# Latent transformer layers with context cross-attention, block self-attention and gated experts

A Trainium2 kernel in raw Bass, and a series of changes to it. Each change is traced through the code, then its result is given.

The kernel updates 256 latent rows in `X` by self-attention, expert layers and a cross-attention over 25088 context rows. The cross-attention runs as 784 chunks, each one context tile of 128 rows and one column of four heads: TensorE writes scores to banks 0 to 3, VectorE takes maxima and reciprocals, ScalarE the exponentials into `EE`, and `mix` adds each chunk into bank 6 or 7 with `VS`. Key and value projections for later tiles are issued between the chunks, and `LAST_ORDER` sets the order of the last 16. The finished heads are copied to `OT`, multiplied by `WO` into banks 4 and 5 and added to `X`.

## The inputs

The reference program's inputs, by name, type and shape:

~~~text
x: float32 [1, 256, 512]
ctx_1024: float32 [1, 25088, 512]
L0_xattn_W: float32 [512, 1024]
L0_xattn_b: float32 [512]
L0_attn_Wqkv: float32 [1536, 512]
L0_attn_bqkv: float32 [1536]
L0_attn_Wo: float32 [512, 512]
L0_attn_bo: float32 [512]
L0_ffn_gate_w: float32 [16, 512]
L0_ffn_gate_bias: float32 [16]
L0_ffn_w1: float32 [16, 384, 512]
L0_ffn_w2: float32 [16, 512, 384]
L0_ffn_w3: float32 [16, 384, 512]
L0_ffn_ws1: float32 [384, 512]
L0_ffn_ws2: float32 [512, 384]
L0_ffn_ws3: float32 [384, 512]
L1_xattn_Wq: float32 [512, 512]
L1_xattn_bq: float32 [512]
L1_xattn_Wk: float32 [512, 512]
L1_xattn_bk: float32 [512]
L1_xattn_Wv: float32 [512, 512]
L1_xattn_bv: float32 [512]
L1_xattn_Wo: float32 [512, 512]
L1_xattn_bo: float32 [512]
L1_attn_w_qkv: float32 [512, 1536]
L1_attn_b_qkv: float32 [1536]
L1_attn_w_o: float32 [512, 512]
L1_attn_b_o: float32 [512]
L1_ffn_gate_w: float32 [512, 8]
L1_ffn_gate_b: float32 [8]
L1_ffn_w1: float32 [8, 512, 2048]
L1_ffn_b1: float32 [8, 2048]
L1_ffn_w2: float32 [8, 2048, 512]
L1_ffn_b2: float32 [8, 512]
L1_ffn_ln_g: float32 [512]
L1_ffn_ln_b: float32 [512]
~~~

## The kernel

This version passes the check below. Parts that the changes do not touch are left out, as marked.

~~~python
from contextlib import ExitStack
import numpy as np
import concourse.bass as bass
from concourse import mybir
P = 128
F32 = mybir.dt.float32
F32R = mybir.dt.float32r
ALU = mybir.AluOpType
ACT = mybir.ActivationFunctionType
AX = mybir.AxisListType
D = 512
NC = 4
NCTX = 25088
GT = 256
NG = NCTX // GT
NT = NCTX // P
NCH = 4 * NT
NST = (NG - 2) // 3
NPAIR = NG // 2
CW = 2 * GT
H = 16
SCALE = float(1.0 / np.sqrt(np.float32(32.0)))
NEG = -1.0e30
C_L0Q, C_L0K, C_L1XQ, C_L1XK, C_L1AQ, C_L1AK = 0, 4, 8, 12, 16, 20
R_L0X, R_L0V, R_L0O, R_XV, R_XO, R_AV, R_AO = range(7)
BSLOT = [0, 1, 2, 3, 0, 1, 2]
NPC = 32
LATE_V = {753: [(128, 0)], 755: [(128, 1)], 757: [(128, 2)], 761: [(129, 0)], 763: [(129, 1)], 765: [(129, 2)], 767: [(130, 0)], 768: [(130, 1)], 769: [(130, 2)], 771: [(131, 0)], 773: [(131, 1)], 775: [(131, 2)]}
TURN_BANK = (4, 5, 0, 1)
TURN_ACT = (0, 1, 9, 11, 13, 15)
AHEAD = 2
V_FIRST = 9
K_PLAN = [((0, 1, 2), (3, 4)), ((5, 6), ()), ((7, 8), (9, 10, 11)), ((), ())]
V_PLAN = [([], []), ([(0, (0, 1))], [(0, (2, 3))]), ([], []), ([(1, (0, 1))], [(1, (2, 3))])]
MIX = 6
RING = 8
PASSES = ((0, 0), (0, 1), (1, 0))
UP_PASSES = ((0, 0), (1, 0), (0, 1))
SEMAPHORES = """
d_x d_bc d_wkv d_bi0 d_bi1 d_bi2 d_bi3 d_c0 d_c1 d_c2 d_c3 d_v0 d_v1 d_v2 d_v3 d_v4 d_v5 d_vkept
d_l0x d_wa d_wao d_f0 d_f1 d_g0 d_raw0 d_raw1 d_raw2 d_wx d_wo d_s0 d_s1 d_q d_u0 d_u1 d_u2 d_u3 d_wl
d_p0 d_p1 d_p2 d_ln d_b2 d_b1 d_out
dve_seq pool_seq const ln_var ln_rstd ln_xn turned xt_dve xt_act
wkv_hi wv_dve wv_pool wk_pool sums early_hi early_lo early_mm early_out p1_mm x_bias mean_rhs mean_mm x_mean
bq_scaled qk_mm qk_out av_mm av_out x_abias sc_mm sc_max sc_exp sc_rcp scaled turn_mm turn_dve turn_act amix_mm amix_out ao_mm x_attn
f0_xs f0_xs_act f0_hi f0_lo f0_plo f0_up f0_silu f0_mul f0_hhi f0_hlo f0_dn f0_acc gate_mm gate_sig gate_comb
ctx_hi ctx_lo kp_mm k_hi k_lo kr_out kr_hi kr_lo q_mm q_out q_split vp_mm v_out s_mm s_max s_exp s_rcp vs mix_mm ot xo_mm x_xo x_xbias
f1_xs f1_xs_act f1_hi f1_lo f1_plo f1_up f1_gelu f1_hhi f1_hlo f1_dn f1_acc g1_mm g1_sub g1_exp g1_comb g1_turn g1_pt b2_mm b2_out f1_half x_lnb y_out
""".split()
class Tally:
    def __init__(self, sem):
        self.sem, self.n = sem, 0
    def up(self, by=1):
        self.n += by
        return by
class Waits:
    def __init__(self, e, sems):
        self.e, self.sems, self.passed = e, sems, {}
    def wait_ge(self, name, value):
        if self.passed.get(name, 0) < value:
            self.passed[name] = value
            self.e.wait_ge(self.sems[name], value)
KEPT = range(2 * NST - 15, 2 * NST - 6)
LAST_Q = NST - 1
def ring_place(r):
    return r if r < KEPT.start else r - len(KEPT)
def cs_place(q):
    return 3 if q == LAST_Q else q % 3
def pair_v(n):
    return [2 * q + j for q in range(NST) for j in range(2) if (3 * q + 2) // 2 == n]
def v_tile(n):
    return 6 * (n // 4) + n % 4
def v_count(t):
    return 4 * (t // 6) + t % 6 + 1 if t % 6 < 4 else 0
LAST = NCH - 16
LAST_ORDER = [(j, c) for c in range(3) for j in range(3)] + [(3, c) for c in range(3)] + [(j, 3) for j in range(4)]
TAIL = NCH - 10
HEADS_OUT = ((0, 2), (2, 3), (3, 4))
HEADS_DONE = [LAST + LAST_ORDER.index((3, c1 - 1)) + 1 for c0, c1 in HEADS_OUT]
def chunk(k):
    if k < LAST:
        return 4 * (k // 16) + k % 4, k % 16 // 4
    j, c = LAST_ORDER[k - LAST]
    return NT - 4 + j, c
def v_free(t):
    return 16 * (t // 4 - 2) + 12 + t % 4 + 1
def d_v(t):
    return f"d_u{t % 2 + 2 * (t // 6 % 2)}", 16 * (t // 12 + 1)
def due_k(k):
    u = (k + AHEAD) // 4 + 4
    return u if u < 2 * NG else None
# ... lines 92 to 96 left out
def v_ends(k):
    return [n for step in range(2) for n, part, cs in due_v(k, step) if part == 2 and cs[-1] == NC - 1]
def turned_by(u, n):
    if n in TURN_ACT:
        return "turn_act", len(TURN_ACT) * u + TURN_ACT.index(n) + 1
    return "turn_dve", (16 - len(TURN_ACT)) * u + sum(m not in TURN_ACT for m in range(n + 1))
def lo0(x, m):
    return ("f0_plo", m + 1) if x == 0 and m < 2 else ("f0_lo", 3 * x + m - 1)
def lo1(n, h):
    return ("f1_plo", 2 * h + 2) if n == 0 else ("f1_lo", 4 * (n - 1) + 2 * h + 2)
def build(nc, a):
    ctx = ExitStack()
    with ctx:
        def sb(name, shape, dt=F32, over=None):
            return (over or ctx).enter_context(nc.sbuf_tensor(name, shape, dt))
        X = sb("X", [P, 2, D])
        XT = sb("XT", [P, NC, 256])
        BI = sb("BI", [P, 4, D])
        BC = sb("BC", [P, 24])
# ... lines 116 to 125 left out
        PB = ctx.enter_context(nc.psum_tensor("PB", [P, 8, 512], F32))
        vscr = nc.dram_tensor("v_scr", (2 * NST, P, D), F32, kind="Internal").ap()
        def bank(b, o=0, n=512):
            return PB[:, b, o:o + n]
        kv_life, ffn_life, life = ExitStack(), ExitStack(), ExitStack()
        WKV = sb("WKV", [P, 4, NC, D], F32R, kv_life)
        RAW = sb("RAW", [P, 3, NC * GT], over=kv_life)
        WF = sb("WF", [P, 2, 3, 1536], over=ffn_life)
        W0 = sb("W0", [P, 4096], over=life)
        AR = sb("AR", [P, 12288], over=life)
        early = ExitStack()
        CS = sb("CS", [P, 4, 2, NC, GT], F32R, early)
        early.close()
        WA = sb("WA", [P, 8192], over=life)
        life.close()
        life = ExitStack()
        WS = sb("WS", [P, 2, 3, 2, 1536], F32R, life)
        XS = sb("XS", [P, 2, NC, 256], F32R, life)
        HS = sb("HS", [P, 2, 3, 2, 256], F32R, life)
        HF = sb("HF", [P, 2, 3, 256], over=life)
# ... lines 146 to 150 left out
        OT = sb("OT", [P, NC, 256], over=late)
        WO = sb("WO", [P, NC, D], over=late)
        late.close()
        CTX = sb("CTX", [P, 2, 2, NC, CW], F32R, life)
        KHL = sb("KHL", [P, 2, 2, 2, CW], F32R, life)
        STK = sb("STK", [P, 2, 4, 2, CW], F32R, life)
        QS = sb("QS", [P, 4, NC, 256], F32R, life)
        V = sb("V", [P, 8, D], over=life)
        KR = sb("KR", [P, 2, CW], over=life)
        VS = sb("VS", [P, RING, P], over=life)
        q_life = ExitStack()
        sb("ee_front", [P, 4, 4, 256], over=q_life)
        QHL = sb("QHL", [P, 2, NC, 256], F32R, q_life)
        q_life.close()
        EE = sb("EE", [P, RING, 4, 256], over=life)
# ... lines 166 to 168 left out
        RW = sb("RW", [P, 3, 4096], over=ctx)
        WSA = sb("WSA", [P, 2, 2, 2048], F32R)
        AL = sb("AL", [P, 12288], over=life)
        life.close()
        WSB = sb("WSB", [P, 2, 2, 2048], F32R)
# ... lines 174 to 176 left out
        LN = sb("LN", [P, 2, D])
        MS = sb("MS", [P, 1024])
        ACC = sb("ACC", [P, 2, D])
        XNM = sb("XNM", [P, 2, D])
        S = {name: ctx.enter_context(nc.semaphore(name)) for name in SEMAPHORES}
        wraw = WF[:, 0].rearrange("p m f -> p (m f)")[:, 0:2048]
        VR = RAW[:, :, :].rearrange("p r f -> p (r f)").rearrange("p (r n) -> p r n", r=6)
        VKEPT = WF[:, 1].rearrange("p m f -> p (m f)").rearrange("p (r n) -> p r n", r=len(KEPT))
        def v_place(r):
            return VKEPT[:, r - KEPT.start] if r in KEPT else VR[:, ring_place(r) % 6]
# ... lines 187 to 189 left out
        SBC = AR[:, 10240:10752].rearrange("p (c i) -> p c i", c=NC)
        class Attention:
            def __init__(self, u, W, A, PT, cq, ck, rv, ro, d_w, mask, blocks, roll):
                NB = len(blocks)
# ... lines 194 to 209 left out
        WL = RW[:, 1:3, :].rearrange("p r f -> p (r f)")
# ... lines 211 to 216 left out
        XNF = AR[:, 6144:7168].rearrange("p (i n) -> p i n", i=2)
        XNX = EE[:, 2].rearrange("p s i -> p (s i)").rearrange("p (i n) -> p i n", i=2)
# ... lines 219 to 226 left out
        KBANK = (6, 7, 6, 3)
        VBANK = {1: 7, 2: 6}
        def k_done(g, part):
            return (("k_hi", "k_lo")[part], 2 * g + 2) if g < 2 else (("kr_hi", "kr_lo")[part], (1, 2)[part] * (2 * (g - 2) + 2))
# ... lines 231 to 244 left out
        def sync_program(e):
            w = Waits(e, S)
            def load_bias(r):
                s = BSLOT[r]
                e.dma_start(BI[:, s, :], a["brow"][r:r + 1, :].to_broadcast([P, D])).then_inc(S[f"d_bi{s}"], 16)
# ... lines 250 to 304 left out
            def load_ctx(g):
                if g >= 3:
                    w.wait_ge("ctx_lo", g - 2)
                e.dma_start(RAW[:, g % 3, :], a["ctx"][g]).then_inc(S[f"d_raw{g % 3}"], 16)
            for b in range(6):
# ... lines 310 to 318 left out
            def stack_k(g):
                if g >= 2:
                    w.wait_ge("s_mm", 16 * (g - 2) + 16)
                for part in range(2):
                    w.wait_ge(*k_done(g, part))
# ... lines 324 to 328 left out
            def fetch_v(t):
                if t >= 8:
                    w.wait_ge("vs", v_free(t))
                r = 2 * (t // 6) + t % 2
                e.dma_start(V[:, t % 8, :], vscr[r]).then_inc(S[d_v(t)[0]], 16)
            stack_k(0)
            w.wait_ge("q_split", 1)
            for s in range(3):
                stack_q(e, s, range(4))
# ... lines 338 to 354 left out
            w.wait_ge("d_s1", 256 * NPAIR)
            e.dma_start(WO[:, :, :], a["l1x"][:, 2048:4096].rearrange("p (c n) -> p c n", c=NC)).then_inc(S["d_wo"], 16)
            w.wait_ge("vp_mm", v_count(NT - 1))
            e.dma_start(WL, a["l1a"]).then_inc(S["d_wl"], 16)
            load_piece(0)
# ... lines 360 to 365 left out
            load_piece(2)
            for n in range(3, NPC):
                load_piece(n)
            for i in range(2):
                w.wait_ge("y_out", i + 1)
                e.dma_start(a["out"][:, i, :], X[:, i, :]).then_inc(S["d_out"], 16)
            w.wait_ge("d_out", 32)
        def tensor_program(e):
            w = Waits(e, S)
            def idle_products(n, b):
                for _ in range(n):
                    e.matmul(bank(b, 0, 128), ident[:, :], ident[:, :], start=True, stop=True)
            def turn_x(u, b=0, idle=(0, 0), ib=5):
                w.wait_ge("const", 1)
                for i in range(2):
                    idle_products(idle[i], ib)
                    w.wait_ge("ln_xn", 2 * u + i + 1)
                    for c in range(NC):
                        m = e.transpose(bank(b + c // 2, 256 * (c % 2) + 128 * i, 128),
                                        xns[u][:, i, 128 * c:128 * c + 128], ident[:, :])
                        if i and c % 2:
                            m.then_inc(S["turned"], 1)
            def wait_xt(u):
                if u != 2 and u != 5:
                    w.wait_ge("xt_dve", (1, 2, 0, 3, 5)[u])
                w.wait_ge("xt_act", (1, 2, 4, 5, 7, 9)[u])
            def early_v(r, parts):
                q, j = r // 2, 128 * (r % 2)
                w.wait_ge("early_hi", q + 1)
                if r >= 3:
                    w.wait_ge("early_out", r - 2)
                for z in parts:
                    xh, wh = PASSES[z]
                    if wh:
                        w.wait_ge("wv_dve", 3)
                        w.wait_ge("wv_pool", 1)
                    if xh:
                        w.wait_ge("early_lo", q + 1)
                    for c in range(NC):
                        w.wait_ge("wkv_hi", c + 1)
                        m = e.matmul(bank(5 + r % 3), CS[:, cs_place(q), xh, c, j:j + 128], WKV[:, 2 + wh, c, :],
                                     start=(z == 0 and c == 0), stop=(z == 2 and c == 3))
                    if z == 2:
                        m.then_inc(S["early_mm"], 1)
# ... lines 410 to 418 left out
                for c in range(NC):
                    m = e.matmul(bank(2 + i), XT[:, c, 128 * i:128 * i + 128], w0[:, 0, c, :],
                                 start=(c == 0), stop=(c == NC - 1))
                m.then_inc(S["p1_mm"], 1)
            w.wait_ge("mean_rhs", 1)
            for c in range(NC):
                m = e.matmul(bank(4), SBC[:, c, :], w0[:, 1, c, :], start=(c == 0), stop=(c == NC - 1))
            m.then_inc(S["mean_mm"], 1)
            early_v(2 * LAST_Q, range(3))
            early_v(2 * LAST_Q + 1, range(2))
            def attention(A):
                u = A.u
                turn_x(1 + 3 * u, 0, (9 * u, 0), 3)
                if u == 0:
                    early_v(2 * LAST_Q + 1, (2,))
                else:
                    idle_products(2, 3)
                wait_xt(1 + 3 * u)
                w.wait_ge(A.d_w, 16)
                def project(c, qk):
                    z = 2 * c + qk
                    if z >= 2:
                        w.wait_ge("qk_out", 8 * u + z - 1)
                    elif u == 0:
                        w.wait_ge("early_out", 2 * LAST_Q + 1)
                    o = 512 * qk + 128 * c
                    for k in range(NC):
                        m = e.matmul(bank(6 + qk, 0, 256), A.wq[:, k, o:o + 128], XT[:, k, :],
                                     start=(k == 0), stop=(k == NC - 1))
                    m.then_inc(S["qk_mm"], 1)
                def values(i):
# ... lines 450 to 453 left out
                    m.then_inc(S["av_mm"], 1)
                def scores(c):
                    w.wait_ge("qk_out", 8 * u + 2 * c + 2)
                    if c:
                        w.wait_ge("sc_max", 3 * (4 * u + c - 1) + 1)
                    for i in range(2):
                        z0, nz = A.rng[i][0], len(A.rng[i])
                        j0 = A.blocks[z0][1]
                        for s in range(4):
                            r = slice(32 * s, 32 * s + 32)
                            m = e.matmul(bank(s, 128 * z0, 128 * nz), A.QT[r, c, 128 * i:128 * i + 128],
                                         A.KT[r, c, 128 * j0:128 * (j0 + nz)], start=True, stop=True)
                    m.then_inc(S["sc_mm"], 1)
                def turn(c, heads=range(4)):
                    for s in heads:
# ... lines 469 to 477 left out
                        m.then_inc(S["turn_mm"], 1)
                def mix(c):
                    for s in range(4):
                        w.wait_ge(*turned_by(u, 4 * c + s))
                    w.wait_ge("av_out", 2 * u + 2)
                    if c >= 2:
                        w.wait_ge("amix_out", 4 * u + c - 1)
                    for z, (i, j) in enumerate(A.blocks):
                        for s in range(4):
                            h = 4 * c + s
                            m = e.matmul(
                                PB[32 * s:32 * s + 32, 6 + c % 2, 128 * i:128 * i + 128],
                                A.V[:, j, 32 * h:32 * h + 32], A.PT[c % 2][:, s, 128 * z:128 * z + 128],
                                start=(z == A.rng[i][0]), stop=(z == A.rng[i][-1]), skip_group_check=True)
                    m.then_inc(S["amix_mm"], 1)
# ... lines 493 to 578 left out
            def project_k(u, kb=4, steps=range(3 * NC)):
                q, ch = u // 4, u % 4
                w.wait_ge("ctx_lo", 2 * q + 2)
                for n in steps:
                    z, c = n // NC, n % NC
# ... lines 584 to 586 left out
                    if n == 3 * NC - 1:
                        m.then_inc(S["kp_mm"], 1)
            def project_v(n, part, cs=range(NC)):
                t = v_tile(n)
                q, j = t // 4, 128 * (t % 4)
                if part == 0 and cs[0] == 0:
                    w.wait_ge("ctx_lo", t // 2 + 1)
                    if n == 1:
                        w.wait_ge("k_lo", 2)
                    elif n == 2:
                        w.wait_ge("k_lo", 3)
                    elif n:
                        w.wait_ge("v_out", n if n > 3 else 1)
                xh, wh = PASSES[part]
                for c in cs:
                    m = e.matmul(bank(VBANK.get(n, 5)), CTX[:, q % 2, xh, c, j:j + 128], WKV[:, 2 + wh, c, :],
                                 start=(part == 0 and c == 0), stop=(part == 2 and c == 3))
                if part == 2 and cs[-1] == NC - 1:
                    m.then_inc(S["vp_mm"], 1)
            def scores(k, half):
                t, c = chunk(k)
                g, j = 2 * (t // 4) + c // 2, 128 * (t % 4)
                w.wait_ge(f"d_s{g % 2}", 256 * (g // 2 + 1))
                if k >= 2:
                    w.wait_ge("s_exp", 2 * (k - 2) + half + 1)
                for s in (2 * half, 2 * half + 1):
                    m = e.matmul(bank(2 * (k % 2) + half, 256 * (s % 2), 256), STK[:, g % 2, s, c % 2, j:j + 128],
                                 QS[:, s, c, :], start=True, stop=True)
                m.then_inc(S["s_mm"], 1)
            def mix(k):
                t, c = chunk(k)
                b = k % RING
                w.wait_ge("vs", k + 1)
                if k >= HEADS_DONE[1]:
                    w.wait_ge("ot", 2)
                for s in range(4):
                    m = e.matmul(
                        PB[32 * s:32 * s + 32, 6 + c // 2, 256 * (c % 2):256 * (c % 2) + 256],
                        VS[:, b, 32 * s:32 * s + 32], EE[:, b, s, :],
                        start=(t == 0 and c % 2 == 0), stop=(t == NT - 1), skip_group_check=True)
                m.then_inc(S["mix_mm"], 1)
            for u in range(2):
                project_k(u, KBANK[u])
            turn_x(3)
            wait_xt(3)
            w.wait_ge("d_wx", 16)
            for c4 in range(NC):
                for c in range(NC):
                    m = e.matmul(bank(2 + c4, 0, 256), wqx[:, c, 128 * c4:128 * c4 + 128], XT[:, c, :],
                                 start=(c == 0), stop=(c == NC - 1))
                m.then_inc(S["q_mm"], 1)
            w.wait_ge("k_lo", 1)
            project_k(2, KBANK[2])
            w.wait_ge("q_out", 2)
            project_k(3, KBANK[3])
            w.wait_ge("q_split", 1)
            for m in range(V_FIRST):
                project_v(m // 3, m % 3)
            w.wait_ge("k_lo", 4)
            def project(k, step):
                u, steps = due_k(k), K_PLAN[(k + AHEAD) % 4][step]
                if u and steps:
                    if steps[0] == 0 and u > 4:
                        w.wait_ge("kr_out", u - 4)
                    project_k(u, steps=steps)
                for v in due_v(k, step):
                    project_v(*v)
            for k in range(-AHEAD, 0):
                for step in range(2):
                    project(k, step)
            w.wait_ge("d_q", 256)
            def project_heads(c, i):
                w.wait_ge("ot", max(c, 1))
                w.wait_ge("d_wo", 16)
                w.wait_ge("kr_out", 2 * NG - 4)
                w.wait_ge("v_out", v_count(NT - 1))
                m = e.matmul(bank(4 + i), OT[:, c, 128 * i:128 * i + 128], WO[:, c, :], start=(c == 0), stop=(c == NC - 1))
                if c == NC - 1:
                    m.then_inc(S["xo_mm"], 1)
            for k in range(TAIL):
                first, last = k % MIX == 0, k % MIX == MIX - 1
                scores(k, 0)
                if first:
                    scores(k, 1)
                project(k, 0)
                if last:
                    project(k, 1)
                if not first:
                    scores(k, 1)
                if not last:
                    project(k, 1)
                if k % MIX == MIX - 1:
                    for n in range(max(k - MIX - 1, 0), k - 1):
                        mix(n)
            for k in range(TAIL, NCH):
                scores(k, 0)
                project(k, 0)
                if k == NCH - 1:
                    project_heads(1, 0)
                scores(k, 1)
                project(k, 1)
                mix(k - 2)
                if k in (NCH - 3, NCH - 2):
                    project_heads(0, k - NCH + 3)
            project_heads(1, 1)
            for i in range(2):
                project_heads(2, i)
            for n in (NCH - 2, NCH - 1):
                mix(n)
            for i in range(2):
                project_heads(3, i)
            attention(attn[1])
            turn_x(5, 6, (0, 10))
            idle_products(2, 5)
            def up1(n):
                pc, f = n // 4, n % 4
                w.wait_ge("f1_hi", 4 * pc + 2)
                w.wait_ge("f1_xs", 1)
                w.wait_ge("f1_xs_act", 1)
                if n >= 4:
                    w.wait_ge("f1_gelu", n - 3)
                for z, (wh, xh) in enumerate(UP_PASSES):
                    if wh:
# ... lines 710 to 760 left out
        def scalar_program(e):
            w = Waits(e, S)
            def move_xt(u):
                w.wait_ge("turned", 2 * u + 2)
                e.activation(XT[:, 2:4, :], bank(1).rearrange("p (c i) -> p c i", c=2), ACT.Copy).then_inc(S["xt_act"], 1)
            w.wait_ge("d_wkv", 16)
            for c in range(NC):
                z = slice(512 * c, 512 * c + 512)
                e.activation(WKV[:, 2, c, :], wraw[:, z], ACT.Copy).then_inc(S["wkv_hi"], 1)
            for n in range(NPAIR):
                for r in pair_v(n)[0:2:2]:
# ... lines 772 to 775 left out
                    if 3 <= q < LAST_Q:
                        w.wait_ge("early_mm", 2 * (q - 3) + 2)
                    e.activation(CS[:, cs_place(q), 0].rearrange("p c j -> p (c j)"), src, ACT.Copy).then_inc(S["early_hi"], 1)
                if n in (12, 15, 18, 21):
                    c = (n - 12) // 3
                    if c == 0:
                        w.wait_ge("d_wkv", 32)
                    z = slice(512 * c, 512 * c + 512)
                    e.activation(WKV[:, 0, c, :], wraw[:, z], ACT.Copy).then_inc(S["wkv_hi"], 1)
                for r in pair_v(n - 5):
                    if r < KEPT.start:
# ... lines 787 to 790 left out
            def split0(x, m):
# ... lines 792 to 795 left out
                if x >= 2 and m == 2:
                    w.wait_ge("f0_dn", 2 * (x - 2) + 2)
                e.activation(WS[:, r, m, 0, :], WF[:, r, m, :], ACT.Copy).then_inc(S["f0_hi"], 1)
            def attention(A):
                u = A.u
                def project_out(c, qk):
                    w.wait_ge("qk_mm", 8 * u + 2 * c + qk + 1)
                    src = bank(6 + qk, 0, 256)
                    if qk:
                        m = e.activation(A.KT[:, c, :], src, ACT.Identity, bias=BC[:, A.ck + c:A.ck + c + 1])
                    else:
                        m = e.activation(A.QT[:, c, :], src, ACT.Identity, bias=bq[:, u, c:c + 1], scale=SCALE)
                    m.then_inc(S["qk_out"], 1)
                def exps(c):
                    w.wait_ge("sc_max", 3 * (4 * u + c) + 3)
                    for s in range(4):
                        for i in range(2):
                            z0, nz = A.rng[i][0], len(A.rng[i])
                            v = A.SM[:, c, s, 128 * z0:128 * (z0 + nz)]
                            m = e.activation(v, v, ACT.Exp, bias=nm_a[:, c, s, i:i + 1],
                                             accum_out=su_a[:, 4 * c + s, i:i + 1])
                    m.then_inc(S["sc_exp"], 1)
                def turned_out(n):
                    w.wait_ge("turn_mm", 16 * u + n + 1)
                    if n >= 8:
                        w.wait_ge("amix_mm", 4 * u + n // 4 - 1)
                    e.activation(A.PT[n // 4 % 2][:, n % 4, :], bank(TURN_BANK[n % 4], 0, A.W), ACT.Copy).then_inc(S["turn_act"], 1)
                w.wait_ge("d_bc", 16)
                w.wait_ge("bq_scaled", 1)
                for c, qk in ((0, 0), (0, 1), (1, 0)):
                    project_out(c, qk)
                if u == 0:
                    w.wait_ge("mean_mm", 1)
                    split0(0, 0)
                project_out(1, 1)
                project_out(2, 0)
                exps(0)
                project_out(2, 1)
                project_out(3, 0)
                exps(1)
                project_out(3, 1)
                exps(2)
                for n in TURN_ACT[0:2]:
                    turned_out(n)
                exps(3)
                for n in TURN_ACT[2:4]:
                    turned_out(n)
                if u == 0:
                    split0(0, 1)
                for n in TURN_ACT[4:6]:
                    turned_out(n)
            def take_xt(u, XS_, name):
                w.wait_ge("turned", 2 * u + 2)
                e.activation(XS_[:, 0, 2:4, :], bank(7).rearrange("p (c i) -> p c i", c=2), ACT.Copy).then_inc(S[name + "_act"], 1)
                for b in (1, 0):
                    if b == 0:
                        w.wait_ge(name, 2)
                    e.activation(XT[:, 2 * b:2 * b + 2, :], bank(6 + b).rearrange("p (c i) -> p c i", c=2),
                                 ACT.Copy).then_inc(S["xt_act"], 1)
            def silu(n):
                w.wait_ge("f0_up", n + 1)
# ... lines 857 to 864 left out
            for x in range(17):
                for k in range(3):
# ... lines 867 to 870 left out
                    if x + 1 < 17:
                        split0(x + 1, k)
            def k_hi(u):
                w.wait_ge("kp_mm", u + 1)
                e.activation(KHL[:, u // 2, 0, u % 2, :], bank(KBANK[u]), ACT.Identity,
                             bias=BC[:, C_L1XK + u:C_L1XK + u + 1]).then_inc(S["k_hi"], 1)
            def exps(k, half):
                b = k % RING
                w.wait_ge("s_max", 2 * k + half + 1)
                if k >= RING:
                    w.wait_ge("mix_mm", k - RING + 1)
                for s in (2 * half, 2 * half + 1):
                    m = e.activation(EE[:, b, s, :], bank(2 * (k % 2) + half, 256 * (s % 2), 256), ACT.Exp,
                                     bias=nm[:, b, s:s + 1], accum_out=su[:, b, s:s + 1])
                m.then_inc(S["s_exp"], 1)
            for u in range(2):
                k_hi(u)
            move_xt(3)
            for u in range(2, 4):
                k_hi(u)
                w.wait_ge("q_split", 1)
                stack_q(e, 3, ((0, 1), (2, 3))[u - 2])
            for k in range(NCH):
                exps(k, 0)
                exps(k, 1)
            def split1(n, h):
                src = RW[:, n % 3, 2048 * h:2048 * h + 2048]
                w.wait_ge(f"d_p{n % 3}", 16 * (n // 3 + 1))
                if n >= 2:
                    w.wait_ge("f1_dn" if h else "f1_up", 4 * (n - 2) + 4)
                for p in range(2):
                    z = slice(1024 * p, 1024 * p + 1024)
                    e.activation(WS1[n % 2][:, h, 0, z], src[:, z], ACT.Copy).then_inc(S["f1_hi"], 1)
            def gelu(n):
                w.wait_ge("f1_up", n + 1)
                if n >= 4:
                    w.wait_ge("f1_hlo", n - 3)
                e.activation(HF1[:, n % 4, :], bank(n % 4, 0, 256), ACT.Gelu,
                             bias=b1[:, n:n + 1]).then_inc(S["f1_gelu"], 1)
# ... lines 910 to 912 left out
            d, s, o = XT[:, 2:4, :], bank(1).rearrange("p (c i) -> p c i", c=2), attn[1].roll
            e.activation(d[:, :, 0:256 - o], s[:, :, o:256], ACT.Copy).then_inc(S["xt_act"], 1)
            e.activation(d[:, :, 256 - o:256], s[:, :, 0:o], ACT.Copy).then_inc(S["xt_act"], 1)
            attention(attn[1])
            take_xt(5, XS1, "f1_xs")
# ... lines 918 to 925 left out
        def vector_program(e):
            w = Waits(e, S)
            seq = Tally(S["dve_seq"])
            def moments(src, i):
                e.bn_stats(st[:, i, :], src[:, i, :]).then_inc(seq.sem, seq.up())
                e.wait_ge(seq.sem, seq.n)
                e.bn_aggr(mv[:, i, :], st[:, i, :]).then_inc(seq.sem, seq.up())
                e.wait_ge(seq.sem, seq.n)
                e.tensor_scalar(rstd[:, i:i + 1], mv[:, i, 1:2], 1e-5, None, ALU.add).then_inc(S["ln_var"], 1)
# ... lines 935 to 938 left out
            def move_xt(u):
                w.wait_ge("turned", 2 * u + 1)
                e.tensor_copy(XT[:, 0:2, :], bank(0).rearrange("p (c i) -> p c i", c=2)).then_inc(S["xt_dve"], 1)
# ... lines 942 to 991 left out
            def attention(A):
# ... lines 993 to 1002 left out
                def values_out(i):
                    w.wait_ge("av_mm", 2 * u + i + 1)
                    e.tensor_tensor(A.V[:, i, :], bank(6 + i), BI[:, BSLOT[A.rv], :], ALU.add).then_inc(S["av_out"], 1)
                def maxima(c):
                    n = 4 * u + c
                    w.wait_ge("sc_mm", n + 1)
                    e.tensor_tensor(A.SM[:, c], PB[:, 0:4, 0:A.W], A.mask[:, 0:A.W].unsqueeze(1).to_broadcast([P, 4, A.W]),
                                    ALU.add).then_inc(S["sc_max"], 1)
                    w.wait_ge("sc_max", 3 * n + 1)
                    for i in range(2):
                        z0, nz = A.rng[i][0], len(A.rng[i])
                        e.tensor_reduce(nm_a[:, c, :, i], A.SM[:, c, :, 128 * z0:128 * (z0 + nz)],
                                        axis=AX.X, op=ALU.max, negate=True).then_inc(S["sc_max"], 1)
                def reciprocals(c):
                    w.wait_ge("sc_exp", 4 * u + c + 1)
                    e.reciprocal(rc_a[:, 4 * c:4 * c + 4], su_a[:, 4 * c:4 * c + 4]).then_inc(S["sc_rcp"], 1)
# ... lines 1019 to 1133 left out
            def experts_ranked(i):
                ranks(rk[:, 16 * i:16 * i + 16], v[:, 16 * i:16 * i + 16], 16, 1)
# ... lines 1136 to 1149 left out
            def split_hi(g, parts=range(2)):
                w.wait_ge(f"d_raw{g % 3}", 16 * (g // 3 + 1))
                if g >= 4:
                    w.wait_ge("kp_mm", 4 * (g // 2 - 2) + 4)
                    if v_count(2 * (g - 4) + 1):
                        w.wait_ge("vp_mm", v_count(2 * (g - 4) + 1))
                z = slice(GT * (g % 2), GT * (g % 2) + GT)
                for p in parts:
                    e.tensor_copy(CTX[:, g // 2 % 2, 0, 2 * p:2 * p + 2, z],
                                  RAW[:, g % 3, 512 * p:512 * p + 512].rearrange("p (c j) -> p c j", c=2)).then_inc(S["ctx_hi"], 1)
            def split_lo(g):
                w.wait_ge("ctx_hi", 2 * g + 2)
                z = slice(GT * (g % 2), GT * (g % 2) + GT)
                e.tensor_tensor(CTX[:, g // 2 % 2, 1, :, z], RAW[:, g % 3, :].rearrange("p (c j) -> p c j", c=NC),
                                CTX[:, g // 2 % 2, 0, :, z].bitcast(F32), ALU.subtract).then_inc(S["ctx_lo"], 1)
            split0(0, 2)
            split0(1, 0)
# ... lines 1167 to 1171 left out
            for x in range(1, 17):
                for k in range(3):
# ... lines 1174 to 1194 left out
                    elif k < 2:
                        (split_hi, split_lo)[k](0)
            def k_lo(u):
                w.wait_ge("k_hi", u + 1)
                e.scalar_tensor_tensor(
                    out=KHL[:, u // 2, 1, u % 2, :], in0=bank(KBANK[u]), scalar=BC[:, C_L1XK + u:C_L1XK + u + 1],
                    in1=KHL[:, u // 2, 0, u % 2, :].bitcast(F32), op0=ALU.add, op1=ALU.subtract).then_inc(S["k_lo"], 1)
            def k_raw(u):
                n, ch = u - 4, u % 4
                w.wait_ge("kp_mm", u + 1)
                if n >= 2:
                    w.wait_ge("kr_lo", 2 * (n - 1))
                e.tensor_scalar(KR[:, n % 2, :], bank(4), BC[:, C_L1XK + ch:C_L1XK + ch + 1], None,
                                ALU.add).then_inc(S["kr_out"], 1)
            def v_out(n):
                t = v_tile(n)
                w.wait_ge("vp_mm", n + 1)
                if t >= 8:
                    w.wait_ge("vs", v_free(t))
                e.tensor_tensor(V[:, t % 8, :], bank(VBANK.get(n, 5)), BI[:, BSLOT[R_XV], :], ALU.add).then_inc(S["v_out"], 1)
            def maxima(k, half):
                w.wait_ge("s_mm", 2 * k + half + 1)
                e.tensor_reduce(
                    nm[:, k % RING, 2 * half:2 * half + 2], bank(2 * (k % 2) + half).rearrange("p (s i) -> p s i", s=2),
                    axis=AX.X, op=ALU.max, negate=True).then_inc(S["s_max"], 1)
            def reciprocals(k):
                w.wait_ge("s_exp", 2 * k + 2)
                e.reciprocal(rc[:, k % RING, :], su[:, k % RING, :]).then_inc(S["s_rcp"], 1)
            def heads_out(n):
                c0, c1 = HEADS_OUT[n]
                w.wait_ge("mix_mm", HEADS_DONE[n])
                e.tensor_copy(OT[:, c0:c1, :].rearrange("p c i -> p (c i)"),
                              bank(6 + c0 // 2, 256 * (c0 % 2), 256 * (c1 - c0))).then_inc(S["ot"], 1)
            split_hi(1)
            split_lo(1)
            for i in range(2):
                add0(16, i)
                if i:
                    normalised(3, 0)
                w.wait_ge("f0_acc", 33 + i)
                moments(X, i)
            normalised(3, 1)
            for u in range(2):
                k_lo(u)
            move_xt(3)
            split_hi(2)
            for c4 in range(NC):
                w.wait_ge("q_mm", c4 + 1)
                e.tensor_scalar(qf[:, 256 * c4:256 * c4 + 256], bank(2 + c4, 0, 256),
                                BC[:, C_L1XQ + c4:C_L1XQ + c4 + 1], SCALE, ALU.add, ALU.mult).then_inc(S["q_out"], 1)
            hl = [QHL[:, h].rearrange("p c j -> p (c j)") for h in range(2)]
            w.wait_ge("q_out", NC)
            e.tensor_copy(hl[0], qf).then_inc(seq.sem, seq.up())
            e.wait_ge(seq.sem, seq.n)
            e.tensor_tensor(hl[1], qf, hl[0].bitcast(F32), ALU.subtract).then_inc(S["q_split"], 1)
            for u in range(2, 4):
                k_lo(u)
            split_hi(3)
            for n in range(3):
                v_out(n)
            split_hi(4, (0,))
            for k in range(NCH):
                if (k + AHEAD) % 4 == 3 and due_k(k):
                    k_raw(due_k(k))
                for n in v_ends(k - 1):
                    v_out(n)
                maxima(k, 0)
                maxima(k, 1)
                if k >= 1:
                    reciprocals(k - 1)
                if k in (NCH - 4, NCH - 3):
                    heads_out(k - NCH + 4)
                if k in (8, 9):
                    w.wait_ge("d_bi0", 32)
                    e.tensor_tensor(X[:, k - 8, :], X[:, k - 8, :], BI[:, BSLOT[R_XO], :], ALU.add).then_inc(S["x_xbias"], 1)
                if (k + AHEAD) % 8 in (0, 4) and (k + AHEAD) // 8 + 4 < NG:
                    split_hi((k + AHEAD) // 8 + 4, ((0, 4).index((k + AHEAD) % 8),))
            reciprocals(NCH - 1)
            heads_out(2)
            w.wait_ge("x_xbias", 2)
            for i in range(2):
                w.wait_ge("xo_mm", i + 1)
                e.tensor_tensor(X[:, i, :], X[:, i, :], bank(4 + i), ALU.add).then_inc(S["x_xo"], 1)
                w.wait_ge("x_xo", i + 1)
                moments(X, i)
            for i in range(2):
                normalised(4, i)
            attention(attn[1])
            split_xt(5, XS1, "f1_xs")
            def split1(n, h):
                src = RW[:, n % 3, 2048 * h:2048 * h + 2048]
                for p in range(2):
                    z = slice(1024 * p, 1024 * p + 1024)
                    w.wait_ge("f1_hi", 4 * n + 2 * h + p + 1)
                    e.tensor_tensor(WS1[n % 2][:, h, 1, z], src[:, z], WS1[n % 2][:, h, 0, z].bitcast(F32),
                                    ALU.subtract).then_inc(S["f1_lo"], 1)
# ... lines 1291 to 1306 left out
            def logits_less_max():
# ... lines 1308 to 1312 left out
                e.wait_ge(seq.sem, seq.n)
                e.tensor_reduce(mxv, l3, axis=AX.X, op=ALU.max).then_inc(seq.sem, seq.up())
                e.wait_ge(seq.sem, seq.n)
                e.tensor_tensor(t3, l3, mxv.unsqueeze(2).to_broadcast([P, 2, 8]), ALU.subtract).then_inc(S["g1_sub"], 1)
# ... lines 1317 to 1366 left out
        def gpsimd_program(e):
            w = Waits(e, S)
            seq = Tally(S["pool_seq"])
            def chained(m):
                m.then_inc(seq.sem, seq.up())
                e.wait_ge(seq.sem, seq.n)
# ... lines 1373 to 1392 left out
            def rstd_of(u, i):
                w.wait_ge("ln_var", 2 * u + i + 1)
                e.tensor_tensor(rstd[:, i:i + 1], rstd[:, i:i + 1], half[:, i:i + 1], ALU.pow).then_inc(S["ln_rstd"], 1)
            w.wait_ge("wkv_hi", 2)
            e.tensor_tensor(WKV[:, 3, 1, :], wraw[:, 512:1024], WKV[:, 2, 1, :].bitcast(F32),
# ... lines 1398 to 1415 left out
            def attention(A):
                u = A.u
                def scaled(c, h):
                    w.wait_ge("sc_rcp", 4 * u + c + 1)
                    r = rc_a[:, 4 * c + 2 * h:4 * c + 2 * h + 2]
                    for i in range(2):
                        z0, n = A.rng[i][0], 128 * len(A.rng[i])
                        v = A.SM[:, c, 2 * h:2 * h + 2, 128 * z0:128 * z0 + n]
                        m = e.tensor_tensor(v, v, r[:, :, i].unsqueeze(2).to_broadcast([P, 2, n]), ALU.mult)
                    m.then_inc(S["scaled"], 1)
                for c in range(NC):
                    for h in range(2):
                        scaled(c, h)
# ... lines 1429 to 1449 left out
            def split_lo(g, parts):
                for c in parts:
                    w.wait_ge("ctx_hi", 2 * g + c // 2 + 1)
                    z = slice(GT * (g % 2), GT * (g % 2) + GT)
                    m = e.tensor_tensor(CTX[:, g // 2 % 2, 1, c, z], RAW[:, g % 3, GT * c:GT * c + GT],
                                        CTX[:, g // 2 % 2, 0, c, z].bitcast(F32), ALU.subtract)
                    if c == NC - 1:
                        m.then_inc(S["ctx_lo"], 1)
# ... lines 1458 to 1496 left out
            def split1(h):
                for p in range(2):
                    z = slice(1024 * p, 1024 * p + 1024)
                    w.wait_ge("f1_hi", 2 * h + p + 1)
                    e.tensor_tensor(WSA[:, h, 1, z], RW[:, 0, 2048 * h:2048 * h + 2048][:, z],
                                    WSA[:, h, 0, z].bitcast(F32), ALU.subtract).then_inc(S["f1_plo"], 1)
# ... lines 1503 to 1518 left out
        def _(e):
            sync_program(e)
        @block.tensor
        def _(e):
            tensor_program(e)
        @block.scalar
        def _(e):
            scalar_program(e)
        @block.vector
        def _(e):
            vector_program(e)
        @block.gpsimd
        def _(e):
            gpsimd_program(e)
def layout(inp):
    f = {k: np.asarray(v) for k, v in inp.items()}
    def rows(w):
        return w.reshape(-1, P, w.shape[-1]).transpose(1, 0, 2)
    def cols(v):
        return v.reshape(-1, P).T
    def flat(*parts):
        return np.ascontiguousarray(np.concatenate([p.reshape(P, -1) for p in parts], axis=1))
    def rep(v):
        return np.broadcast_to(v.reshape(1, -1), (P, v.size))
# ... lines 1543 to 1574 left out
def kernel(**inputs):
# ... lines 1576 to 1579 left out
    aps = {k: nc.dram_tensor(f"in_{k}", v.shape, mybir.dt.from_np(v.dtype), kind="ExternalInput").ap()
           for k, v in arrays.items()}
    aps["out"] = nc.dram_tensor("out_x", (P, 2, D), F32, kind="ExternalOutput").ap()
# ... lines 1583 to 1587 left out
~~~

## The check

Each version is built for the chip and then run in the instruction-level simulator with its race detector on. The run must end, and the outputs must be finite and agree with the reference within bounds. A version can fail by a data race (a PSUM bank conflict among them), a semaphore race, a deadlock, NaN or inf, wrong values, a read of memory that it has not written, or a refusal by the build. The simulator fills memory that was never written with NaN and refuses most reads of bytes that still belong to an earlier tile.

## Change 1, to the kernel above

~~~diff
--- before.py
+++ after.py
@@ -44,7 +44,7 @@
 wkv_hi wv_dve wv_pool wk_pool sums early_hi early_lo early_mm early_out p1_mm x_bias mean_rhs mean_mm x_mean
 bq_scaled qk_mm qk_out av_mm av_out x_abias sc_mm sc_max sc_exp sc_rcp scaled turn_mm turn_dve turn_act amix_mm amix_out ao_mm x_attn
 f0_xs f0_xs_act f0_hi f0_lo f0_plo f0_up f0_silu f0_mul f0_hhi f0_hlo f0_dn f0_acc gate_mm gate_sig gate_comb
-ctx_hi ctx_lo kp_mm k_hi k_lo kr_out kr_hi kr_lo q_mm q_out q_split vp_mm v_out s_mm s_max s_exp s_rcp vs mix_mm ot xo_mm x_xo x_xbias
+ctx_hi ctx_lo kp_mm k_hi k_lo kr_out kr_hi kr_lo q_mm q_out q_split vp_mm v_out s_mm s_max s_exp s_rcp vs mix_mm ot_dve ot_act xo_mm x_xo x_xbias
 f1_xs f1_xs_act f1_hi f1_lo f1_plo f1_up f1_gelu f1_hhi f1_hlo f1_dn f1_acc g1_mm g1_sub g1_exp g1_comb g1_turn g1_pt b2_mm b2_out f1_half x_lnb y_out
 """.split()
 class Tally:
@@ -375,10 +375,10 @@
             def idle_products(n, b):
                 for _ in range(n):
                     e.matmul(bank(b, 0, 128), ident[:, :], ident[:, :], start=True, stop=True)
-            def turn_x(u, b=0, idle=(0, 0), ib=5):
+            def turn_x(u, b=0, idle=(0, 0)):
                 w.wait_ge("const", 1)
                 for i in range(2):
-                    idle_products(idle[i], ib)
+                    idle_products(idle[i], 5)
                     w.wait_ge("ln_xn", 2 * u + i + 1)
                     for c in range(NC):
                         m = e.transpose(bank(b + c // 2, 256 * (c % 2) + 128 * i, 128),
@@ -428,11 +428,11 @@
             early_v(2 * LAST_Q + 1, range(2))
             def attention(A):
                 u = A.u
-                turn_x(1 + 3 * u, 0, (9 * u, 0), 3)
+                turn_x(1 + 3 * u, 0, (9 * u, 0))
                 if u == 0:
                     early_v(2 * LAST_Q + 1, (2,))
                 else:
-                    idle_products(2, 3)
+                    idle_products(2, 5)
                 wait_xt(1 + 3 * u)
                 w.wait_ge(A.d_w, 16)
                 def project(c, qk):
@@ -617,8 +617,6 @@
                 t, c = chunk(k)
                 b = k % RING
                 w.wait_ge("vs", k + 1)
-                if k >= HEADS_DONE[1]:
-                    w.wait_ge("ot", 2)
                 for s in range(4):
                     m = e.matmul(
                         PB[32 * s:32 * s + 32, 6 + c // 2, 256 * (c % 2):256 * (c % 2) + 256],
@@ -655,15 +653,7 @@
                 for step in range(2):
                     project(k, step)
             w.wait_ge("d_q", 256)
-            def project_heads(c, i):
-                w.wait_ge("ot", max(c, 1))
-                w.wait_ge("d_wo", 16)
-                w.wait_ge("kr_out", 2 * NG - 4)
-                w.wait_ge("v_out", v_count(NT - 1))
-                m = e.matmul(bank(4 + i), OT[:, c, 128 * i:128 * i + 128], WO[:, c, :], start=(c == 0), stop=(c == NC - 1))
-                if c == NC - 1:
-                    m.then_inc(S["xo_mm"], 1)
-            for k in range(TAIL):
+            for k in range(NCH):
                 first, last = k % MIX == 0, k % MIX == MIX - 1
                 scores(k, 0)
                 if first:
@@ -678,23 +668,19 @@
                 if k % MIX == MIX - 1:
                     for n in range(max(k - MIX - 1, 0), k - 1):
                         mix(n)
-            for k in range(TAIL, NCH):
-                scores(k, 0)
-                project(k, 0)
-                if k == NCH - 1:
-                    project_heads(1, 0)
-                scores(k, 1)
-                project(k, 1)
-                mix(k - 2)
-                if k in (NCH - 3, NCH - 2):
-                    project_heads(0, k - NCH + 3)
-            project_heads(1, 1)
-            for i in range(2):
-                project_heads(2, i)
-            for n in (NCH - 2, NCH - 1):
+            for n in range(NCH - NCH % MIX - 2, NCH):
                 mix(n)
-            for i in range(2):
-                project_heads(3, i)
+            w.wait_ge("ot_dve", 1)
+            w.wait_ge("d_wo", 16)
+            for i in range(2):
+                for c in range(2):
+                    e.matmul(bank(2 + i), OT[:, c, 128 * i:128 * i + 128], WO[:, c, :], start=(c == 0), stop=False)
+            w.wait_ge("ot_act", 1)
+            for i in range(2):
+                for c in range(2, NC):
+                    m = e.matmul(bank(2 + i), OT[:, c, 128 * i:128 * i + 128], WO[:, c, :],
+                                 start=False, stop=(c == NC - 1))
+                m.then_inc(S["xo_mm"], 1)
             attention(attn[1])
             turn_x(5, 6, (0, 10))
             idle_products(2, 5)
@@ -893,6 +879,8 @@
             for k in range(NCH):
                 exps(k, 0)
                 exps(k, 1)
+            w.wait_ge("mix_mm", NCH)
+            e.activation(OT[:, 2:4, :].rearrange("p c i -> p (c i)"), bank(7), ACT.Copy).then_inc(S["ot_act"], 1)
             def split1(n, h):
                 src = RW[:, n % 3, 2048 * h:2048 * h + 2048]
                 w.wait_ge(f"d_p{n % 3}", 16 * (n // 3 + 1))
@@ -1220,11 +1208,6 @@
             def reciprocals(k):
                 w.wait_ge("s_exp", 2 * k + 2)
                 e.reciprocal(rc[:, k % RING, :], su[:, k % RING, :]).then_inc(S["s_rcp"], 1)
-            def heads_out(n):
-                c0, c1 = HEADS_OUT[n]
-                w.wait_ge("mix_mm", HEADS_DONE[n])
-                e.tensor_copy(OT[:, c0:c1, :].rearrange("p c i -> p (c i)"),
-                              bank(6 + c0 // 2, 256 * (c0 % 2), 256 * (c1 - c0))).then_inc(S["ot"], 1)
             split_hi(1)
             split_lo(1)
             for i in range(2):
@@ -1262,19 +1245,18 @@
                 maxima(k, 1)
                 if k >= 1:
                     reciprocals(k - 1)
-                if k in (NCH - 4, NCH - 3):
-                    heads_out(k - NCH + 4)
                 if k in (8, 9):
                     w.wait_ge("d_bi0", 32)
                     e.tensor_tensor(X[:, k - 8, :], X[:, k - 8, :], BI[:, BSLOT[R_XO], :], ALU.add).then_inc(S["x_xbias"], 1)
                 if (k + AHEAD) % 8 in (0, 4) and (k + AHEAD) // 8 + 4 < NG:
                     split_hi((k + AHEAD) // 8 + 4, ((0, 4).index((k + AHEAD) % 8),))
             reciprocals(NCH - 1)
-            heads_out(2)
+            w.wait_ge("mix_mm", NCH - 2)
+            e.tensor_copy(OT[:, 0:2, :].rearrange("p c i -> p (c i)"), bank(6)).then_inc(S["ot_dve"], 1)
             w.wait_ge("x_xbias", 2)
             for i in range(2):
                 w.wait_ge("xo_mm", i + 1)
-                e.tensor_tensor(X[:, i, :], X[:, i, :], bank(4 + i), ALU.add).then_inc(S["x_xo"], 1)
+                e.tensor_tensor(X[:, i, :], X[:, i, :], bank(2 + i), ALU.add).then_inc(S["x_xo"], 1)
                 w.wait_ge("x_xo", i + 1)
                 moments(X, i)
             for i in range(2):
~~~

The change drops `heads_out` and `project_heads`, copies bank 6 to `OT` on the vector engine and bank 7 on the scalar engine after the mixes, projects into banks 2 and 3, and idles on bank 5. Two things are to be checked: whether `mix_mm` at `NCH - 2` covers every mix into bank 6, and whether all `exps` reads of banks 2 and 3 end before the `WO` matmuls write there.

`mix(k)` writes bank `6 + c // 2`, so columns 0 and 1 go to bank 6. `LAST_ORDER` holds (3, 1) at index 10, which is chunk 778; chunk 779 is (3, 2) and chunks 780 to 783 have column 3, all bank 7. The batch at `k = 779` issues mixes 772 to 777 and the closing loop 778 to 783. The Trainium skill's page "PSUM — Partial Sum Buffer" states that matmuls complete in program order, so `mix_mm` at 782 covers bank 6. ScalarE copies bank 7 only at 784.

Odd chunks score into banks 2 and 3, the last being 783. `reciprocals(NCH - 1)` waits for `s_exp` at 1568, the full 2 · 784, ahead of the copy that raises `ot_dve`. Each `exps` waits for its `s_max`, so the maxima reads have ended too. TensorE waits for `ot_dve` before the first `WO` matmul.

`x_xo` then reads banks 2 and 3 while the nine idle products ahead of `ln_xn` write bank 5, whose `v_out` reads precede the `ot_dve` copy in VectorE's FIFO queue.

Verdict: it passes the check.

Result: the version passed the check.

## Change 2, on top of change 1

~~~diff
--- before.py
+++ after.py
@@ -73,10 +73,7 @@
 def v_count(t):
     return 4 * (t // 6) + t % 6 + 1 if t % 6 < 4 else 0
 LAST = NCH - 16
-LAST_ORDER = [(j, c) for c in range(3) for j in range(3)] + [(3, c) for c in range(3)] + [(j, 3) for j in range(4)]
-TAIL = NCH - 10
-HEADS_OUT = ((0, 2), (2, 3), (3, 4))
-HEADS_DONE = [LAST + LAST_ORDER.index((3, c1 - 1)) + 1 for c0, c1 in HEADS_OUT]
+LAST_ORDER = [(j, c) for half in range(2) for j in range(3) for c in (2 * half, 2 * half + 1)] + [(3, c) for c in range(NC)]
 def chunk(k):
     if k < LAST:
         return 4 * (k // 16) + k % 4, k % 16 // 4
~~~

The change gives `LAST_ORDER` a new order, by halves of the chunk columns with tile 3 at the end, and deletes `TAIL`, `HEADS_OUT` and `HEADS_DONE`. Two things are to be checked: whether each chunk of the new order finds its `V` tile and `STK` half delivered in time, and whether the last mixes into bank 6 fall within the `NCH - 2` counts of `mix_mm` awaited before `ot_dve`.

The new order gives chunks 768 to 773 to columns 0 and 1 of tiles 192 to 194, 774 to 779 to columns 2 and 3, and 780 to 783 to tile 195. `scores` waits for `d_s0` or `d_s1` at 256 · 49. `stack_k(96)` and `stack_k(97)` need `s_mm` at 1520 and 1536, which is chunk 767 at most, and `due_k` ends its key projections at `k = 765`. All of that lies below `LAST`. `LATE_V` finishes values 128 to 131 at chunks 757, 765, 769 and 775; tiles 192 to 195 are first scored at 768, 770, 772 and 780. Mixes follow later: 766 to 771 at `k = 773`, 772 to 777 at 779, the rest after the loop. TensorE therefore never waits in `mix` for a tile it has yet to project.

(3, 1) is at index 13, chunk 781, the 782nd mix; 782 and 783 are (3, 2) and (3, 3) in bank 7. The wait for `NCH - 2` = 782 covers bank 6 exactly. `chunk` reads only `LAST`, `LAST_ORDER` and `NT`, and no printed line uses the deleted names.

Verdict: it passes the check.

Result: the version passed the check.

## Change 3, to the kernel above

~~~diff
--- before.py
+++ after.py
@@ -432,7 +432,7 @@
                 if u == 0:
                     early_v(2 * LAST_Q + 1, (2,))
                 else:
-                    idle_products(2, 3)
+                    idle_products(2, 5)
                 wait_xt(1 + 3 * u)
                 w.wait_ge(A.d_w, 16)
                 def project(c, qk):
~~~

The change moves the two idle products that the second `attention` issues after `turn_x` from bank 3 to bank 5. Two things are to be checked: whether the `ln_xn` waits in `turn_x` order the vector engine's `x_xo` read of bank 5 before these products, and whether the next use of bank 5 in `attention` depends on nothing the products overwrite.

`project_heads` sums into `bank(4 + i)`, and VectorE adds bank 5 to `X` at `i = 1`. It then waits for `x_xo` at 2 before `moments(X, 1)`, which raises `ln_var` to 10, the count that `rstd_of(4, 1)` waits for. `normalised(4, i)` is called after that loop. In `turn_x(4, …)` TensorE waits for `ln_xn` at 9 and then at 10, and the two products follow in the same stream. `ln_xn` at 10 stands behind `x_xo` at 2, so the read of bank 5 has ended. The nine products issued ahead of these waits stay on bank 3, and the `v_out` reads of bank 5 were awaited at 132 in `project_heads`.

Each idle product has `start=True, stop=True` and writes 128 columns of sums already added to `X`. In `attention`, `project` uses banks 6 and 7 and `scores` banks 0 to 3. Bank 5 comes back through `TURN_BANK`, and `turned_out(1)` reads it only at `turn_mm` 18. The Trainium skill's page "TensorE: Matmul & The Clock Gate" says matmuls start and end in program order, so that count follows the idle products and nothing reads what they wrote.

Verdict: it passes the check.

Result: the version passed the check.

## Change 4, to the kernel above

~~~diff
--- before.py
+++ after.py
@@ -1262,7 +1262,7 @@
                 maxima(k, 1)
                 if k >= 1:
                     reciprocals(k - 1)
-                if k in (NCH - 4, NCH - 3):
+                if k >= NCH - 4 and k < NCH - 1:
                     heads_out(k - NCH + 4)
                 if k in (8, 9):
                     w.wait_ge("d_bi0", 32)
~~~

The change widens the condition in the vector loop so that `heads_out` is also called at `k = NCH - 2`, while the call of `heads_out(2)` after the loop stays. Two things are to be checked: whether every count of `ot` still means the copy its waiters expect, and whether `mix_mm` can reach `HEADS_DONE[2]` before the vector engine issues `maxima` for chunk `NCH - 1`.

`heads_out(n)` raises `ot` once a call. The calls at 780 and 781 give 1 and 2, the new one at 782 has `n = 2` and would give 3, the call after the loop 4. `project_heads(c, i)` waits for `max(c, 1)` and `mix` for 2, so counts 1 to 3 keep their copies. The repeated call would rewrite `OT[:, 3, :]` with nothing ordering it after the reads of `project_heads(3, i)`. That is a second fault, but VectorE never reaches it.

`HEADS_DONE[2]` is 768 + 15 + 1 = 784, every mix. In iteration 782 VectorE has issued `maxima` for 782 and `reciprocals(781)`, then waits there. TensorE issues `mix(781)`, bringing `mix_mm` to 782, and stops at `mix(782)`, whose `vs` count needs `reciprocals(782)`, issued in iteration 783. `mix(783)` reads `EE` behind `vs` alone, so it stands behind `exps(783, 0)`, which waits for `s_max` at 2 · 783 + 1 = 1567. Only `maxima(783, 0)` raises that, and it sits behind VectorE's wait. `mix_mm` stays two short, and the circle is closed.

Verdict: it deadlocks.

Result: the version deadlocked.

~~~text
DeadlockException: Deadlock detected!
simulate(): machine quiescent with 50 timeline(s) still parked — deadlock:
  core 0 I-18554: parked on DeviceAcquire { device: Engine { engine: PE, component: WAIT_STAGE }, role: OTHER, parts: DeviceParts { mask: 65535, mode: 0 } }
  core 0 I-18554: parked on SemWait { wait: SyncWait { sync_type: semaphore, id: 217, ant_name: Some("vs"), wait_mode: sem_ge_imm, wait_value: Some(783), wait_reg: None }, receive_overhead_ns: 29 }
  core 0 I-18555: parked on DeviceAcquire { device: Engine { engine: PE, component: WAIT_STAGE }, role: OTHER, parts: DeviceParts { mask: 65535, mode: 0 } }
  core 0 I-18556: parked on DeviceAcquire { device: Engine { engine: PE, component: WAIT_STAGE }, role: OTHER, parts: DeviceParts { mask: 65535, mode: 0 } }
[cut]
~~~
